# A change to a kernel

A Trainium2 kernel in raw Bass. Each change is traced through the code before it is run; then its result is given, and at the end why.

## The inputs

From the reference program:

~~~python
kernel_name = 'mk_adj_preln_d4_adj_128_f2ca2a'
~~~

The reference program's inputs, by name, type and shape:

~~~text
x: float32 [64, 256, 128]
adj: float32 [64, 256, 256]
L0_gnn_W: float32 [128, 128]
L0_gnn_b: float32 [128]
L1_gnn_att_w: float32 [256]
L1_gnn_att_b: float32 []
L2_gnn_W1: float32 [256, 128]
L2_gnn_b1: float32 [128]
L2_gnn_g1: float32 [128]
L2_gnn_be1: float32 [128]
L2_gnn_W2: float32 [256, 128]
L2_gnn_b2: float32 [128]
L2_gnn_g2: float32 [128]
L2_gnn_be2: float32 [128]
L3_gnn_ws0: float32 [128, 128]
L3_gnn_bs0: float32 [128]
L3_gnn_wd0: float32 [128, 128]
L3_gnn_bd0: float32 [128]
L3_gnn_wn0: float32 [128, 128]
L3_gnn_bn0: float32 [128]
L3_gnn_wu0: float32 [384, 128]
L3_gnn_bu0: float32 [128]
L3_gnn_ws1: float32 [128, 128]
L3_gnn_bs1: float32 [128]
L3_gnn_wd1: float32 [128, 128]
L3_gnn_bd1: float32 [128]
L3_gnn_wn1: float32 [128, 128]
L3_gnn_bn1: float32 [128]
L3_gnn_wu1: float32 [384, 128]
L3_gnn_bu1: float32 [128]
L3_gnn_ws2: float32 [256, 128]
L3_gnn_bs2: float32 [128]
L3_gnn_wd2: float32 [256, 128]
L3_gnn_bd2: float32 [128]
L3_gnn_wn2: float32 [256, 128]
L3_gnn_bn2: float32 [128]
L3_gnn_wu2: float32 [384, 128]
L3_gnn_bu2: float32 [128]
L3_gnn_ws3: float32 [384, 128]
L3_gnn_bs3: float32 [128]
L3_gnn_wd3: float32 [384, 128]
L3_gnn_bd3: float32 [128]
L3_gnn_wn3: float32 [384, 128]
L3_gnn_bn3: float32 [128]
L3_gnn_wu3: float32 [384, 128]
L3_gnn_bu3: float32 [128]
~~~

## The kernel

This version passes the check below. Parts that the changes do not touch are left out, as marked.

~~~python
from contextlib import ExitStack
import concourse.bass as bass
from concourse import mybir
P = 128
ALU = mybir.AluOpType
ACT = mybir.ActivationFunctionType
AX = mybir.AxisListType
F32 = mybir.dt.float32
BF16 = mybir.dt.bfloat16
I32 = mybir.dt.int32
U32 = mybir.dt.uint32
B, N, D = 64, 256, 128
NB = N // P
GB = 4
GROUPS = B // GB
# ... lines 16 to 21 left out
    def sb(self, name, shape, dtype=F32):
        return self.stack.enter_context(self.nc.sbuf_tensor(self.prefix + name, shape, dtype))
    def psum(self, name, shape, dtype=F32):
        return self.stack.enter_context(self.nc.psum_tensor(self.prefix + name, shape, dtype))
    def sem(self, name):
        return self.stack.enter_context(self.nc.semaphore(self.prefix + name))
def prepare(nc, w, keep):
    with ExitStack() as stack:
# ... lines 30 to 40 left out
        loaded, consts, turned, copied, folded, kept, widened, biased, stored = (
            s.sem(n) for n in ("loaded", "consts", "turned", "copied", "folded", "kept", "widened", "biased", "stored"))
# ... lines 43 to 51 left out
        def _(sp):
            n = 0
            def load(dst, src):
                sp.dma_start(dst, src).then_inc(loaded, 16)
# ... lines 56 to 75 left out
            sp.wait_ge(loaded, 16 * n)
            sp.sem_inc(stored, 1)
        ident, neg_half = keep["ident"], keep["neg_half"]
        @block.gpsimd
        def _(pool):
            nc.gpsimd.memset(ident[:], 0.0).then_inc(consts, 1)
# ... lines 82 to 90 left out
        def _(pe):
            pe.wait_ge(stored, 1)
            pe.wait_ge(consts, 4)
            def turn(i):
                if i >= 2:
                    pe.wait_ge(copied, i - 1)
                nc.tensor.transpose(ps_turn[i % 2][:, 0:P], raw[:, i, :], ident[:]).then_inc(turned, 1)
# ... lines 98 to 116 left out
        def _(act):
            for i in range(len(tiles)):
                act.wait_ge(turned, i + 1)
                if i >= 2:
                    act.wait_ge(folded, i - 1)
                nc.scalar.activation(rawT[:, i % 2, :], ps_turn[i % 2][:, 0:P], ACT.Copy).then_inc(copied, 1)
        @block.vector
        def _(dve):
            dve.wait_ge(stored, 1)
# ... lines 126 to 155 left out
RANKS = 21
SLOTS = N + 8
# ... lines 158 to 164 stand in the diff
def of(b):
    return slice(b * NB, (b + 1) * NB)
class Plan:
    def __init__(self, nc, start):
        self.nc, self.at, self.number = nc, start, 0
    def take(self, size):
        first = self.at
        self.at += -(-size // 32) * 32
        return first
    def view(self, name, shape, first, dtype=F32):
        return self.nc.alloc_sbuf_tensor_at("v_" + name, shape, dtype, offset=first)
    def sb(self, name, shape, dtype=F32):
        size = 2 if dtype == BF16 else 4
        for n in shape[1:]:
            size *= n
        return self.view(name, shape, self.take(size), dtype)
def network(nc, w, keep, out):
    with ExitStack() as stack:
        s = Scope(nc, stack, "n_")
        ident, neg_half, bc = keep["ident"], keep["neg_half"], keep["broadcast"]
        plan = Plan(nc, keep["free_from"])
# ... lines 186 to 188 left out
        adj_x = plan.sb("adj_x", [P, UNITS, N])
        adj_l3 = plan.sb("adj_l3", [P, GB, NB, N])
# ... lines 191 to 197 stand in the diff
        own = plan.sb("own", [P, UNITS, D])
        hT2 = plan.sb("hT2", [P, GB, N])
        h3 = plan.sb("h3", [P, GB, NB, D])
        W1c, b1c = keep["W1"], bc["L2_gnn_b1"]
# ... lines 202 to 208 stand in the diff
        normed = plan.sb("normed", [P, UNITS, D])
        hn = plan.sb("hn", [P, UNITS, D])
# ... lines 211 to 226 left out
        onehot = plan.view("onehot", [P, 2, NB, UNITS * P], at, BF16)
# ... lines 228 to 231 left out
        diag = [plan.view(f"diag{i}", [P, UNITS, D], at + i * UNITS * D * 4) for i in range(2)]
# ... lines 233 to 260 left out
        n_slots = plan.sb("n_slots", [1, GROUPS], I32)
# ... lines 262 to 279 left out
        names = ("consts", "w1_ready",
# ... lines 281 to 286 left out
                 "u_clipped", "artanh_ready", "sigmoid_ready", "gated", "c_ready", "s_made", "s_read", "norm2_ready",
                 "norm1_ready", "targ_ready", "th_ready", "x1_ready",
# ... lines 289 to 302 stand in the diff
        x_stored = [s.sem(f"x_stored{b}") for b in range(GB)]
        bank_a = s.psum("bank_a", [P, 2, 512])
# ... lines 305 to 311 stand in the diff
        ps_m = [t[:].rearrange("p c (u d) -> p (c u) d", d=D) for t in (bank_b, bank_c)]
        ps_s = [bank_b[:, 0], bank_b[:, 1], bank_a[:, 0], bank_a[:, 1]]
        ps_l3 = [bank_c[:, i].rearrange("p (k n) -> p k n", k=NB) for i in range(2)]
# ... lines 315 to 320 stand in the diff
        def node_terms(b):
            return ps_m[1 - b // 2][:, (b % 2) * 4:(b % 2) * 4 + 4].rearrange("p (k t) d -> p k t d", t=2)
        def wide(t):
            return t[:].rearrange("p (a d) -> p a d", a=1).broadcast_to((P, UNITS, D))
        @block.sync
        def _(sp):
            def load(dst, z, done):
                for b in range(GB):
                    sp.dma_start(dst(b), w["adj"][bass.ds(z * GB + b, 1)].rearrange(
# ... lines 330 to 332 left out
            def load_x(z):
                sp.wait_ge(sem["var0_ready"], z)
                sp.sem_inc(keep["held"], 1)
                sp.dma_start(ring[:, bass.ds((z % RING) * GB, GB)], w["x"][bass.ds(z * GB, GB)].rearrange(
                    "b (k p) d -> p b k d", p=P)).then_inc(x_in, 16)
            def load_extract(a):
# ... lines 339 to 349 stand in the diff
                    sp.wait_ge(sem["signed"], (g + 3) * (2 * UNITS))
                    sp.sem_inc(keep["held"], 1)
                    sp.wait_ge(sem["adj_turned"], (g + 3) * GB)
                    sp.sem_inc(keep["held"], 1)
                    load_l0(g + 3)
                if l3:
                    for b in range(GB):
                        sp.wait_ge(sem["x_ready"], (g - 1) * GB + (b + 1))
                        sp.sem_inc(keep["held"], 1)
                        sp.dma_start(out[bass.ds((g - 1) * GB + b, 1)].rearrange("b (k p) d -> p (b k) d", p=P),
                                     xout[:, b, :, 0]).then_inc(x_stored[b], 16)
                    if refill:
                        sp.wait_ge(sem["f_made"], g * (4 * GB))
                        sp.sem_inc(keep["held"], 1)
                        load_l3(g)
                if l0:
                    load_x(g + 3)
            load_l0(0)
            sp.dma_start(ring[:, 0:GB], w["x"][0:GB].rearrange("b (k p) d -> p b k d", p=P)).then_inc(x_in, 16)
            load_extract(0)
            load_l3(0)
            sp.wait_ge(sem["degree_ready"], 1)
            sp.wait_ge(sem["signed"], 2 * UNITS)
            sp.wait_ge(sem["adj_turned"], GB)
# ... lines 374 to 386 stand in the diff
        def _(pool):
            nc.gpsimd.memset(half[:], 0.5)
            nc.gpsimd.memset(cols[:], 0.0)
            nc.gpsimd.memset(ident16[:], 0.0)
            nc.gpsimd.memset(zero16[:], 0.0)
            nc.gpsimd.iota(node_of[:], [[P, NB]], base=0, channel_multiplier=1, allow_small_or_imprecise_dtypes=True)
# ... lines 393 to 395 left out
            nc.gpsimd.affine_select(out=ident16[:], in_=ident16[:], compare_op=ALU.not_equal, fill=1.0, base=0,
                                    pattern=[[-1, P]], channel_multiplier=1)
# ... lines 398 to 404 stand in the diff
            def layer0_powers(z_):
                pool.wait_ge(sem["var0_ready"], z_ + 1)
# ... lines 407 to 422 left out
            def slots(g):
                pool.wait_ge(sem["slots_ready"], g + 1)
                n = pool.value_load(n_slots[0:1, bass.ds(g, 1)], min_val=7, max_val=N)
                pairs = pool.snap((n + 1) // 2)
                before = pool.snap(count)
                def shift(par, steps, half_):
                    units = slice(half_ * HALF, (half_ + 1) * HALF)
# ... lines 430 to 460 stand in the diff
                    done = pool.snap(a * GB)
                    pool.wait_ge(sem["pc_ready"], a + 1)
# ... lines 463 to 478 left out
                if l1:
                    if u:
                        pool.wait_ge(sem["agg_done"], g + 1)
                        pool.sem_inc(keep["held"], 1)
# ... lines 483 to 494 left out
                if u:
                    pool.wait_ge(sem["mv3_ready"], g + 1)
                    pool.sem_inc(keep["held"], 1)
# ... lines 498 to 509 left out
            mix(-1, l3=False, u=False)
            slots(0)
            mix(0, l3=False)
            with pool.Fori(1, GROUPS - 2) as g:
                slots(g)
                mix(g)
            slots(GROUPS - 2)
            mix(GROUPS - 2, l0=False)
            slots(GROUPS - 1)
            mix(GROUPS - 1, l1=False, l0=False)
            mix(GROUPS, l1=False, l0=False, u=False)
        @block.scalar
        def _(act):
            count = act.alloc_register("before_act")
            n_pairs = act.alloc_register("pairs_act")
            kept = act.alloc_register("chunks_act")
            act.sem_inc(sem["msg_ready"], 6)
            act.sem_inc(sem["diag_ready"], 1)
            act.sem_inc(sem["index_kept"], 1)
            act.reg_mov(count, 0)
            act.reg_mov(kept, 0)
            def count_signs(z_, u):
                if u >= 1:
                    act.wait_ge(sem["signed"], (z_ * UNITS + (u - 1)) * 2 + 2)
                where = bass.ds(z_ * UNITS + u, 1)
# ... lines 535 to 539 left out
            def layer0_degrees(z_):
# ... lines 541 to 549 left out
                act.sem_inc(sem["degree_ready"], 1)
            def layer0_keep_adjT(z_, b):
                act.wait_ge(sem["adj_turned"], z_ * GB + (b + 1))
                nc.scalar.activation(adjT[:, b].rearrange("p k n -> p (k n)"), bank_a[:, b % 2], ACT.Copy)\
                    .then_inc(sem["adjT_kept"], 1)
            def layer0_keep_sums(z_):
                for i in range(2):
                    act.wait_ge(sem["sum_made"], z_ * GB + (2 * i + 2))
                    nc.scalar.activation(sumT[:, 2 * i:2 * i + 2], bank_a[:, i].rearrange("p (b n) -> p b n", b=2),
                                         ACT.Copy).then_inc(sem["sum_kept"], 1)
# ... lines 560 to 563 left out
            def squares(t, b):
# ... lines 565 to 574 left out
                nc.scalar.activation(adjT3[:, b], ps_l3[b % 2], ACT.Copy).then_inc(sem["adjT3_kept"], 1)
            def keep_sd(t, l, b):
# ... lines 577 to 579 left out
                nc.scalar.activation(sd[:, b], ps_l3[b % 2], ACT.Copy).then_inc(sem["sd_kept"], 1)
            def keep_f(t, l, b):
                act.wait_ge(sem["f_made"], t * (4 * GB) + (l * GB + b + 1))
                nc.scalar.activation(fT[:, b, L3_SLOT[l + 1]], ps_f[b % 2], ACT.Tanh,
                                     bias=keep["l3_c"][:, l:l + 1]).then_inc(sem["f_kept"], 1)
# ... lines 585 to 593 stand in the diff
                act.reg_mov(n_pairs, (n + 1) // 2)
            def keep_index():
                chunks = act.snap((act.snap(n_pairs) * 2 + P + 2) // P)
# ... lines 597 to 612 stand in the diff
                    act.wait_ge(sem["m_made"], done + (b + 1))
                    nc.scalar.activation(parts[:, of(b), 0], node_terms(b)[:, :, 0], ACT.Copy).then_inc(sem["hi_ready"], 1)
                def keep_mid(b):
                    act.wait_ge(sem["rest_ready"], done + (b + 1))
                    nc.scalar.activation(parts[:, of(b), 1], m[:, of(b)], ACT.Copy).then_inc(sem["mid_ready"], 1)
# ... lines 618 to 630 left out
            def slots(g):
                pairs = act.snap(n_pairs)
                before = act.snap(count)
                def gelu(par, steps, half_):
                    units = slice(half_ * HALF, (half_ + 1) * HALF)
                    act.wait_ge(sem["z_ready"], steps * 2 + (half_ + 1))
                    act.wait_ge(sem["summed"], steps * 2 + (half_ + 1))
# ... lines 638 to 651 stand in the diff
                        for half_ in range(2):
                            act.wait_ge(sem["z_made"], step * 2 + (half_ + 1))
# ... lines 654 to 660 stand in the diff
                        slot = act.snap(i * 2 + par)
                        act_step(par, act.snap(before + slot), slot)
                act.reg_add(count, count, pairs * 2)
                after = act.snap(count)
                gelu(0, act.snap(after - 1), 1)
# ... lines 666 to 672 stand in the diff
                    act.wait_ge(sem["cols_turned"], a * 2 + (i + 1))
                    for q in range(4):
                        ins = nc.scalar.activation(rows[0:RANKS, 2 * i:2 * i + 2, q],
                                                   bank_a[32 * q:32 * q + RANKS, i].rearrange("p (b n) -> p b n", b=2), ACT.Copy)
                    ins.then_inc(sem["rows_kept"], 1)
                def sigmoid(b):
                    act.wait_ge(sem["gate_made"], a * GB + (b + 1))
                    nc.scalar.activation(gate[:, b], bank_a[:, b % 2], ACT.Sigmoid).then_inc(sem["sigmoid_ready"], 1)
# ... lines 681 to 683 left out
                if l3:
                    for i in range(2):
                        act.wait_ge(sem["h3_turned"], t * 2 + (i + 1))
                        nc.scalar.activation(fT[:, 2 * i:2 * i + 2, 0], bank_c[:, i].rearrange("p (b n) -> p b n", b=2),
                                             ACT.Copy).then_inc(sem["h3_kept"], 1)
                if l1:
                    for i in range(2):
                        act.wait_ge(sem["h_turned"], a * GB + (2 * i + 2))
                        nc.scalar.activation(hT[:, 2 * i:2 * i + 2], bank_a[:, i].rearrange("p (b n) -> p b n", b=2),
                                             ACT.Copy).then_inc(sem["hT_kept"], 1)
                if u:
                    act.wait_ge(sem["agg_done"], g + 1)
                    nc.scalar.activation(aggT[:], ps_agg, ACT.Copy).then_inc(sem["agg_kept"], 1)
# ... lines 697 to 778 left out
                if l0:
                    signs_of(range(4, UNITS))
# ... lines 781 to 787 stand in the diff
                act.preload_act_table_set(GELU_TABLES)
                if l1:
                    start_slots(a, act.snap(count))
# ... lines 791 to 798 left out
            mix(-1, l3=False, u=False)
            slots(0)
            mix(0, l3=False)
            with act.Fori(1, GROUPS - 2) as g:
                slots(g)
                mix(g)
            slots(GROUPS - 2)
            mix(GROUPS - 2, l0=False)
            slots(GROUPS - 1)
            mix(GROUPS - 1, l1=False, l0=False)
            mix(GROUPS, l1=False, l0=False, u=False)
        @block.vector
        def _(dve):
# ... lines 812 to 815 left out
            v.memset(value[:], 0.0)
# ... lines 817 to 824 left out
            count = dve.alloc_register("before_dve")
            dve.sem_inc(sem["z_made"], 2)
            dve.reg_mov(count, 0)
            def nodes(z_):
                first = dve.snap((z_ % RING) * GB)
                return ring[:, bass.ds(first, GB)].rearrange("p b k d -> p (b k) d")
            def split(first):
                two = slice(first, first + 2)
# ... lines 833 to 845 left out
            def layer0_stats(z_):
                dve.wait_ge(x_in, z_ * 16 + 16)
                dve.sem_inc(keep["held"], 1)
# ... lines 849 to 878 left out
            def layer0_moved(z_):
# ... lines 880 to 885 left out
                dve.sem_inc(keep["held"], 1)
# ... lines 887 to 894 left out
            def needed_slots(a):
                dve.wait_ge(sem["signed"], a * (2 * UNITS) + 2 * UNITS)
                group = bass.ds(a * UNITS, UNITS)
# ... lines 898 to 902 left out
            def keep_slots(a):
# ... lines 904 to 906 left out
                v.tensor_scalar(n_slots[0:1, bass.ds(a, 1)], needed_g[:], 7.0, float(N), ALU.max, ALU.min)
                dve.drain().then_inc(sem["slots_ready"], 1)
            def take_slots(a, part_, between=None):
# ... lines 910 to 914 left out
                dve.sem_inc(keep["held"], 1)
                n = dve.value_load(n_slots[0:1, bass.ds(a, 1)], min_val=7, max_val=N)
                full = dve.snap(((n + 1) // 2 * 2 + 10) // 8 - 1)
                def eight(r, more):
# ... lines 919 to 923 left out
                    v.tensor_copy(value[:, these, bass.ds(r * 8, 8)], top[:, these])
# ... lines 925 to 928 left out
                    v.tensor_copy(index[:, these, bass.ds(r * 8, 8)], top_at[:, these])
# ... lines 930 to 933 left out
                with dve.Fori(1, full) as r:
# ... lines 935 to 946 left out
            def split_nodes(a):
                for b in range(GB):
                    dve.wait_ge(sem["hi_ready"], a * GB + (b + 1))
                    v.tensor_tensor(m[:, of(b)], node_terms(b)[:, :, 0], parts[:, of(b), 0],
                                    ALU.subtract).then_inc(sem["rest_ready"], 1)
# ... lines 952 to 960 stand in the diff
                pairs = dve.snap((n + 1) // 2)
                before = dve.snap(count)
                def normalise(par, half_):
                    for u in range(half_ * HALF, (half_ + 1) * HALF):
                        ins = v.scalar_tensor_tensor(z[par][:, u], ps_m[par][:, u], prstd[:, u:u + 1],
                                                     bc["L2_gnn_g1"][:], ALU.mult, ALU.mult)
                    ins.then_inc(sem["z_made"], 1)
                def dve_step(par, step, first=False):
                    for half_ in range(2):
                        dve.wait_ge(sem["gathered"], (step + g) * 2 + (half_ + 1))
                        for two in range(half_ * (HALF // 2), (half_ + 1) * (HALF // 2)):
                            ins = v.bn_stats(pstats[:, par, two].rearrange("p u c -> p (u c)"),
                                             ps_m[par][:, 2 * two:2 * two + 2].rearrange("p u d -> p d u"))
                        ins.then_inc(sem["stats_done"], 1)
                        if not first:
                            dve.wait_ge(sem["prstd_ready"], step + 1)
                            dve.wait_ge(sem["msg_ready"], step * 2 + (half_ + 1))
                            normalise(1 - par, half_)
                    dve.wait_ge(sem["stats_done"], step * 2 + 2)
                    v.tensor_scalar(pvar[:].rearrange("p (q u) -> p q u", u=2), pstats[:, par, :, :, 2], 1.0 / D, LN_EPS,
                                    ALU.mult, ALU.add).then_inc(sem["pvar_ready"], 1)
                    pick(dve.snap(step + g * 2 + 2), par)
                dve_step(0, before, first=True)
                dve_step(1, dve.snap(before + 1))
                with dve.Fori(1, pairs) as i:
                    for par in range(2):
                        dve_step(par, dve.snap(before + (i * 2 + par)))
                dve.reg_add(count, count, pairs * 2)
                after = dve.snap(count)
                dve.wait_ge(sem["gathered"], (after + g) * 2 + 2)
                for half_ in range(2):
                    dve.wait_ge(sem["prstd_ready"], after + 1)
                    dve.wait_ge(sem["msg_ready"], after * 2 + (half_ + 1))
                    normalise(1, half_)
            def mix(g, l1=True, l0=True, l3=True, u=True):
# ... lines 996 to 1056 left out
                def update_x():
# ... lines 1058 to 1061 left out
                    dve.sem_inc(keep["held"], 1)
# ... lines 1063 to 1112 left out
                def tangents():
# ... lines 1114 to 1138 left out
                    ins.then_inc(sem["s_read"], 1)
# ... lines 1140 to 1179 left out
                def store_output(b):
                    dve.wait_ge(sem["f_turned"], t * GB + (b + 1))
                    first = dve.snap((t % RING) * GB + b)
# ... lines 1183 to 1245 left out
                if l1:
                    move()
                    after = dve.snap(count)
                    first_ahead = dve.snap(after + a * 2)
# ... lines 1250 to 1253 left out
                if l1:
                    normalise_nodes(a)
                    pick(first_ahead, 0)
# ... lines 1257 to 1264 left out
                if l1:
                    pick(first_ahead + 1, 1)
            for piece in (layer0_stats, layer0_eps, layer0_normed, layer0_scaled, layer0_z, layer0_moved, layer0_variance):
                piece(0)
            mix(-1, l3=False, u=False)
            slots(0)
            mix(0, l3=False)
            with dve.Fori(1, GROUPS - 2) as g:
                slots(g)
                mix(g)
            slots(GROUPS - 2)
            mix(GROUPS - 2, l0=False)
            slots(GROUPS - 1)
            mix(GROUPS - 1, l1=False, l0=False)
            mix(GROUPS, l1=False, l0=False, u=False)
        @block.tensor
        def _(pe):
            pe.wait_ge(sem["consts"], 1)
            pe.wait_ge(sem["w1_ready"], 1)
            count = pe.alloc_register("before_pe")
            n_pairs = pe.alloc_register("pairs_pe")
            turned = pe.alloc_register("chunks_pe")
            pe.sem_inc(sem["summed"], 6)
            pe.reg_mov(count, 0)
            pe.reg_mov(turned, 0)
            def layer0_turn(z_, b):
# ... lines 1291 to 1293 left out
                for ki in range(NB):
                    for kj in range(NB):
                        ins = nc.tensor.transpose(bank_a[:, b % 2, kj * N + ki * P:kj * N + (ki + 1) * P],
                                                  adj_l0[:, b * NB + ki, kj * P:(kj + 1) * P], ident[:])
# ... lines 1298 to 1304 left out
            def layer0_out(z_, b):
                pe.wait_ge(sem["sum_kept"], z_ * 2 + (b // 2 + 1))
                for k in range(NB):
# ... lines 1308 to 1319 stand in the diff
                pairs = pe.snap(n_pairs)
                before = pe.snap(count)
                def gather(par, number, half_):
                    pe.wait_ge(sem["seeded"], number * 2 + (half_ + 1))
                    for u in range(half_ * HALF, (half_ + 1) * HALF):
                        b = u // NB
                        for k in range(NB):
                            for t in range(3):
                                ins = nc.tensor.matmul(ps_m[par][:, u], onehot[:, par, k, u * P:(u + 1) * P],
                                                       parts[:, b * NB + k, t], start=False, stop=False,
                                                       skip_group_check=True)
                    ins.then_inc(sem["gathered"], 1)
# ... lines 1332 to 1339 stand in the diff
                    ins.then_inc(sem["summed"], 1)
                first_ahead = pe.snap(before + g * 2)
                pe.wait_ge(sem["parts_ready"], g * GB + GB)
# ... lines 1343 to 1356 stand in the diff
                            aggregate(par, pe.snap(step - 1), half_)
                pe_step(0, before, 0, first=True)
                pe_step(1, pe.snap(before + 1), 1, second=True)
                with pe.Fori(1, pairs) as i:
                    for par in range(2):
                        slot = pe.snap(i * 2 + par)
                        pe_step(par, pe.snap(before + slot), slot)
                pe.reg_add(count, count, pairs * 2)
                after = pe.snap(count)
                for par in range(2):
                    for half_ in range(2):
                        aggregate(par, pe.snap(after + par - 1), half_)
                for b in range(2):
                    ins = nc.tensor.matmul(bank_d[:, b], zero16[:, 0:P], zero16[:], start=False, stop=True, skip_group_check=True)
                ins.then_inc(sem["agg_done"], 1)
            def mix(g, l1=True, l0=True, l3=True, u=True):
                a, z_, t = g + 1, g + 2, g - 1
                after = pe.snap(count)
                def turn_features():
                    for b in range(GB):
                        for k in range(NB):
                            ins = nc.tensor.transpose(bank_c[:, b // 2, (b % 2) * N + k * P:(b % 2) * N + (k + 1) * P],
                                                      h3[:, b, k], ident[:])
                        if b % 2:
                            ins.then_inc(sem["h3_turned"], 1)
                def turn_adjacency(b):
# ... lines 1383 to 1387 left out
                    for kr in range(NB):
                        for kc in range(NB):
                            ins = nc.tensor.transpose(ps_l3[b % 2][:, kc, kr * P:(kr + 1) * P], adj_l3[:, b, kr, kc * P:(kc + 1) * P],
                                                      ident[:])
                    ins.then_inc(sem["adj3_turned"], 1)
                def spread_norms(b):
# ... lines 1394 to 1396 left out
                    for q in range(2):
                        for k in range(NB):
                            ins = nc.tensor.transpose(ps_norms[b % 2][:, q, k * P:(k + 1) * P],
                                                      inv[:, b, q, k:k + 1].broadcast_to((P, P)), ident[:])
# ... lines 1401 to 1434 left out
                def turn_output(b):
# ... lines 1436 to 1438 left out
                    for k in range(NB):
                        ins = nc.tensor.transpose(ps_out[b % 2][:, k * P:(k + 1) * P],
                                                  fT[:, b, L3_SLOT[4], k * P:(k + 1) * P], ident[:])
                    ins.then_inc(sem["f_turned"], 1)
                def update():
                    pe.wait_ge(sem["agg_kept"], g + 1)
                    for i in range(UNITS):
                        b, k = divmod(i, NB)
                        nc.tensor.matmul(flat_agg[:, i * P:(i + 1) * P], hT2[:, b, k * P:(k + 1) * P], keep["W2"][:, 0],
                                         start=True, stop=False)
                        ins = nc.tensor.matmul(flat_agg[:, i * P:(i + 1) * P], aggT[:, b, k * P:(k + 1) * P], keep["W2"][:, 1],
# ... lines 1450 to 1458 stand in the diff
                            ins = nc.tensor.transpose(quarter(b)[:, k * P:(k + 1) * P], h[:, b * NB + k, 0:D], ident[:])
                        ins.then_inc(sem["h_turned"], 1)
                def attention():
                    if u:
                        pe.wait_ge(sem["z_made"], after * 2 + 2)
# ... lines 1464 to 1471 left out
                    nc.tensor.transpose(bank_b[0:1, 1, 0:P], needed_p[:], ident[:]).then_inc(sem["needed_turned"], 1)
                def turn_cols():
                    pe.wait_ge(sem["cols_ready"], a + 1)
                    for b in range(GB):
                        for k in range(NB):
                            ins = nc.tensor.transpose(quarter(b)[:, k * P:(k + 1) * P],
                                                      cols[:, b * NB + k].rearrange("p q c -> p (q c)"), ident[:])
                        if b % 2:
                            ins.then_inc(sem["cols_turned"], 1)
                def gate_logits(b):
# ... lines 1482 to 1484 left out
                    for kj in range(NB):
                        ins = nc.tensor.matmul(bank_a[:, b % 2, kj * N:(kj + 1) * N], rows[0:RANKS, b, 2, kj * P:(kj + 1) * P],
# ... lines 1487 to 1499 left out
                def support(b):
                    if b < 2:
                        pe.wait_ge(sem["index_kept"], pe.snap(turned) + 1)
# ... lines 1503 to 1513 left out
                def load_slots():
                    pe.wait_ge(sem["slots_ready"], a + 1)
                    n = pe.value_load(n_slots[0:1, bass.ds(a, 1)], min_val=7, max_val=N)
                    pe.reg_mov(n_pairs, (n + 1) // 2)
                def turn_index():
                    pe.wait_ge(sem["pair_read"], a * GB + GB)
                    pe.wait_ge(sem["index_ready"], a + 1)
                    chunks = pe.snap((pe.snap(n_pairs) * 2 + P + 2) // P)
                    first = pe.snap(turned)
                    with pe.Fori(0, chunks) as c:
                        pe.wait_ge(sem["index_kept"], first + c + 1)
                        for i in range(UNITS):
                            ins = nc.tensor.matmul(ps_index[:, i * P:(i + 1) * P], index[:, i, bass.ds(c * P, P)], ident16[:],
# ... lines 1527 to 1544 stand in the diff
                    pe.wait_ge(sem["h2_kept"], a + 1)
                    if l3:
                        pe.wait_ge(sem["sd_kept"], (t + 1) * (4 * GB))
# ... lines 1548 to 1561 left out
                if u or l3:
                    pe.wait_ge(sem["z_made"], after * 2 + 2)
# ... lines 1564 to 1639 left out
                    for b in range(GB):
                        support(b)
# ... lines 1642 to 1649 stand in the diff
                if l1:
                    start_slots()
# ... lines 1652 to 1665 left out
            mix(-1, l3=False, u=False)
            slots(0)
            mix(0, l3=False)
            with pe.Fori(1, GROUPS - 2) as g:
                slots(g)
                mix(g)
            slots(GROUPS - 2)
            mix(GROUPS - 2, l0=False)
            slots(GROUPS - 1)
            mix(GROUPS - 1, l1=False, l0=False)
            mix(GROUPS, l1=False, l0=False, u=False)
def build(nc, w, out):
    with ExitStack() as stack:
# ... lines 1679 to 1681 left out
        keep = {
            "ident": s.sb("ident", [P, P]), "neg_half": s.sb("neg_half", [P, 16]),
            "ones16": s.sb("ones16", [P, P], BF16),
            "broadcast": bc,
            "held": s.sem("held"),
# ... lines 1687 to 1697 left out
def kernel(**inputs):
# ... lines 1699 to 1703 left out
    for name in INPUTS:
# ... lines 1705 to 1708 left out
        w[name] = nc.dram_tensor("in_" + name, a.shape, mybir.dt.from_np(a.dtype), kind="ExternalInput").ap()
# ... lines 1710 to 1712 left out
~~~

## The check

Each version is built for the chip and then run in the instruction-level simulator with its race detector on. The run must end, and the outputs must be finite and agree with the reference within bounds. A version can fail by a data race, a semaphore race, a deadlock, NaN or inf, wrong values, a read of memory that it has not written, or a refusal by the build. The simulator fills memory that was never written with NaN and refuses most reads of bytes that still belong to an earlier tile. The race detector takes semaphore waits and drains, with what follows from them, as order. Queue order serves between TensorE's matmuls and transposes, except in the row-tile case below; on another engine it does not order a compute instruction's write after an earlier compute instruction's read, whatever the distance. It also counts as data races, when nothing orders them, two engines on one PSUM bank and 32-partition quadrant, reads included; two matmuls from different row tiles of one tiling mode into one bank and quadrant; and two Pool instructions in which different Q7 cores both read or both write the same 16 partitions, the cores being counted from each operand's start partition. A wait on an engine's compute instruction covers its earlier compute instructions. Most reads of SBUF or PSUM bytes last written under another tensor's name are refused, padding included.

## Change 1, to the kernel above

~~~diff
--- before.py
+++ after.py
@@ -158,7 +158,6 @@
 CHUNKS = -(-SLOTS // P)
 UNITS = GB * NB
 HALF = UNITS // 2
-BY_ACT = 6
 LOWEST = -3.4028235e38
 RING = 4
 L3_SLOT = (0, 1, 2, 2, 2)
@@ -191,7 +190,7 @@
         cols = plan.sb("cols", [P, UNITS, 4, 32])
         sign_sums = plan.sb("sign_sums", [P, 2, B * NB])
         value = plan.sb("value", [P, UNITS, SLOTS])
-        indexT = plan.sb("indexT", [P, CHUNKS, UNITS * P], BF16)
+        indexT = plan.sb("indexT", [P, UNITS * P], BF16)
         at = plan.take(UNITS * 3 * P * 2)
         parts = plan.view("parts", [P, UNITS, 3, D], at, BF16)
         index = plan.view("index", [P, UNITS, CHUNKS * P], at, BF16)
@@ -202,7 +201,7 @@
         ident16 = plan.sb("ident16", [P, P], BF16)
         zero16 = plan.sb("zero16", [P, 4 * P], BF16)
         node_of = plan.sb("node_of", [P, NB])
-        spread = plan.sb("spread", [P, UNITS * P], BF16)
+        spread = plan.sb("spread", [P, 2, UNITS * P], BF16)
         junk = plan.sb("junk", [P, 2, N], BF16)
         signs = junk
         junk3 = plan.sb("junk3", [P, 2, N], BF16)
@@ -289,14 +288,16 @@
                  "index_cleared", "needed_ready", "needed_turned", "slots_ready", "index_ready", "index_turned", "index_kept",
                  "nvar_ready", "nrstd_ready", "normed_ready", "h2_turned", "h2_kept", "m_made", "own_ready", "hi_ready",
                  "rest_ready", "mid_ready", "parts_ready", "bits_set", "seeded",
-                 "spread_made", "spread_kept", "onehot_ready", "gathered", "stats_done", "pvar_ready", "prstd_ready",
-                 "diag_ready", "diag2_ready", "summed", "z_made", "z_ready", "msg_ready", "agg_done", "agg_kept",
+                 "onehot_ready", "gathered", "stats_done", "pvar_ready", "prstd_ready",
+                 "diag_ready", "summed", "z_made", "z_ready", "msg_ready", "agg_done", "agg_kept",
                  "upd_made", "upd_read", "upd_var_ready", "upd_rstd_ready", "upd_scaled", "upd_shifted", "x2_ready",
                  "mv3_ready", "var3_ready", "rstd3_ready", "h3_ready", "h3_turned", "h3_kept", "adj3_turned",
                  "adjT3_kept", "row_squared", "col_squared", "summed3", "clamped3", "inv_ready", "norms_spread",
                  "scaled3", "sd_made", "sd_kept", "f_made", "f_kept", "f_turned", "x_ready")
         sem = {n: s.sem(n) for n in names}
         x_in = s.sem("x_in")
+        index_stored = s.sem("index_stored")
+        spread_in = [s.sem(f"spread_in{i}") for i in range(2)]
         adj_in = [s.sem(f"adj_in{b}") for b in range(GB)]
         adjx_in = [s.sem(f"adjx_in{b}") for b in range(GB)]
         adj3_in = [s.sem(f"adj3_in{b}") for b in range(GB)]
@@ -305,7 +306,6 @@
         bank_b = s.psum("bank_b", [P, 2, 512])
         bank_c = s.psum("bank_c", [P, 2, 512])
         bank_d = s.psum("bank_d", [P, 2, 512])
-        ps_spread = bank_a[:].rearrange("p c n -> p (c n)")
         flat_agg = bank_d[:].rearrange("p c n -> p (c n)")
         ps_agg = flat_agg.rearrange("p (b n) -> p b n", b=GB)
         ps_index = bank_b[:].rearrange("p c n -> p (c n)")
@@ -315,6 +315,7 @@
         ps_norms = [bank_d[:, i].rearrange("p (k n) -> p k n", k=NB) for i in range(2)]
         ps_f = [bank_d[:, i, 0:N] for i in range(2)]
         ps_out = [bank_d[:, i, N:2 * N] for i in range(2)]
+        slot_rows = nc.dram_tensor("slot_rows", (CHUNKS * P, UNITS * P), BF16, kind="Internal").ap()
         block = stack.enter_context(nc.Block())
         def quarter(b):
             return bank_a[:, b // 2, (b % 2) * N:(b % 2) * N + N]
@@ -339,11 +340,49 @@
                 load(lambda b: adj_x[:, of(b)], a, adjx_in)
             def load_l3(t):
                 load(lambda b: adj_l3[:, b], t, adj3_in)
-            def mix(g, extract=True, l0=True, l3=True, refill=True):
+            n_pairs = sp.alloc_register("pairs_sp")
+            count = sp.alloc_register("before_sp")
+            stored = sp.alloc_register("chunks_sp")
+            sp.reg_mov(count, 0)
+            sp.reg_mov(stored, 0)
+            sp.sem_inc(index_stored, 16)
+            def spread_out(slot, par):
+                sp.dma_start(spread[:, par], slot_rows[bass.ds(slot, 1)].broadcast_to((P, UNITS * P)))\
+                    .then_inc(spread_in[par], 16)
+            def first_spreads(a):
+                sp.wait_ge(sem["slots_ready"], a + 1)
+                sp.sem_inc(keep["held"], 1)
+                n = sp.value_load(n_slots[0:1, bass.ds(a, 1)], min_val=7, max_val=N)
+                sp.reg_mov(n_pairs, (n + 1) // 2)
+                chunks = sp.snap((sp.snap(n_pairs) * 2 + P + 2) // P)
+                first = sp.snap(stored)
+                with sp.Fori(0, chunks) as c:
+                    sp.wait_ge(sem["index_kept"], first + c + 2)
+                    sp.sem_inc(keep["held"], 1)
+                    sp.dma_start(slot_rows[bass.ds(c * P, P)], indexT[:]).then_inc(index_stored, 16)
+                sp.reg_add(stored, stored, chunks)
+                sp.wait_ge(index_stored, sp.snap(stored) * 16 + 16)
+                sp.sem_inc(keep["held"], 1)
+                sp.wait_ge(sem["onehot_ready"], sp.snap(count) + (a * 2 + 1))
+                sp.sem_inc(keep["held"], 1)
+                for par in range(2):
+                    spread_out(par, par)
+            def slots(a):
+                pairs = sp.snap(n_pairs)
+                before = sp.snap(sp.snap(count) + a * 2)
+                with sp.Fori(1, pairs + 1) as i:
+                    for par in range(2):
+                        sp.wait_ge(sem["onehot_ready"], before + (i * 2 + par))
+                        sp.sem_inc(keep["held"], 1)
+                        spread_out(i * 2 + par, par)
+                sp.reg_add(count, count, pairs * 2)
+            def mix(g, extract=True, l0=True, l3=True, refill=True, l1=True):
                 if extract:
                     sp.wait_ge(sem["index_ready"], g + 2)
                     sp.sem_inc(keep["held"], 1)
                     load_extract(g + 2)
+                if l1:
+                    first_spreads(g + 1)
                 if l0:
                     sp.wait_ge(sem["degree_ready"], g + 3)
                     sp.sem_inc(keep["held"], 1)
@@ -374,13 +413,18 @@
             load_l0(1)
             load_x(1)
             mix(-1, l3=False)
+            slots(0)
             mix(0, l3=False)
+            slots(1)
             with sp.Fori(1, GROUPS - 3) as g:
                 mix(g)
+                slots(g + 1)
             mix(GROUPS - 3, l0=False)
+            slots(GROUPS - 2)
             mix(GROUPS - 2, extract=False, l0=False)
-            mix(GROUPS - 1, extract=False, l0=False)
-            mix(GROUPS, extract=False, l0=False, refill=False)
+            slots(GROUPS - 1)
+            mix(GROUPS - 1, extract=False, l0=False, l1=False)
+            mix(GROUPS, extract=False, l0=False, refill=False, l1=False)
             for b in range(GB):
                 sp.wait_ge(x_stored[b], 16 * GROUPS)
         @block.gpsimd
@@ -398,7 +442,6 @@
             pool.drain().then_inc(sem["consts"], 1)
             minus_half = neg_half[:, 0:UNITS]
             count = pool.alloc_register("before_pool")
-            pool.sem_inc(sem["diag2_ready"], 1)
             pool.sem_inc(sem["prstd_ready"], 1)
             pool.sem_inc(sem["z_ready"], 2)
             pool.reg_mov(count, 0)
@@ -430,31 +473,22 @@
                     pool.wait_ge(sem["z_made"], steps * 2 + (half_ + 1))
                     nc.gpsimd.tensor_tensor(z[par][:, units], z[par][:, units], wide(bc["L2_gnn_be1"])[:, units],
                                             ALU.add).then_inc(sem["z_ready"], 1)
-                def diagonals(par, steps, slot):
-                    pool.wait_ge(sem["summed"], steps * 2 + 2)
-                    for u in range(BY_ACT, UNITS):
-                        ins = nc.gpsimd.tensor_tensor(diag[par][:, u], ident[:],
-                                                      value[:, u, bass.ds(slot, 1)].broadcast_to((P, P)), ALU.mult)
-                    ins.then_inc(sem["diag2_ready"], 1)
-                def pool_step(par, step, slot, first=False):
+                def pool_step(par, step, first=False):
                     if not first:
                         shift(1 - par, step, 0)
                     pool.wait_ge(sem["pvar_ready"], step + 1)
                     nc.gpsimd.tensor_tensor(prstd[:], pvar[:], minus_half, ALU.pow).then_inc(sem["prstd_ready"], 1)
                     if not first:
                         shift(1 - par, step, 1)
-                        diagonals(1 - par, step, slot - 1)
-                pool_step(0, before, 0, first=True)
-                pool_step(1, pool.snap(before + 1), 1)
+                pool_step(0, before, first=True)
+                pool_step(1, pool.snap(before + 1))
                 with pool.Fori(1, pairs) as i:
                     for par in range(2):
-                        slot = pool.snap(i * 2 + par)
-                        pool_step(par, pool.snap(before + slot), slot)
+                        pool_step(par, pool.snap(before + (i * 2 + par)))
                 pool.reg_add(count, count, pairs * 2)
                 after = pool.snap(count)
                 shift(1, after, 0)
                 shift(1, after, 1)
-                diagonals(1, after, pool.snap(pairs * 2 - 1))
             def mix(g, l1=True, l0=True, l3=True, u=True):
                 a, z_, t = g + 1, g + 2, g - 1
                 if l1:
@@ -585,9 +619,6 @@
             def seed(par, half_):
                 units = slice(half_ * HALF, (half_ + 1) * HALF)
                 nc.scalar.activation(ps_m[par][:, units], own[:, units], ACT.Copy).then_inc(sem["seeded"], 1)
-            def keep_spread(g, ahead):
-                act.wait_ge(sem["spread_made"], ahead + (g + 1))
-                nc.scalar.activation(spread[:], ps_spread, ACT.Copy).then_inc(sem["spread_kept"], 1)
             def load_slots(a):
                 act.wait_ge(sem["slots_ready"], a + 1)
                 n = act.value_load(n_slots[0:1, bass.ds(a, 1)], min_val=7, max_val=N)
@@ -597,16 +628,13 @@
                 first = act.snap(kept)
                 with act.Fori(0, chunks) as c:
                     act.wait_ge(sem["index_turned"], first + c + 1)
-                    nc.scalar.activation(indexT[:, bass.ds(c, 1)].rearrange("p a n -> p (a n)"), ps_index,
-                                         ACT.Copy).then_inc(sem["index_kept"], 1)
+                    act.wait_ge(index_stored, (first + c) * 16 + 16)
+                    nc.scalar.activation(indexT[:], ps_index, ACT.Copy).then_inc(sem["index_kept"], 1)
                 act.reg_add(kept, kept, chunks)
             def start_slots(g, before):
-                first_ahead = act.snap(before + g * 2)
                 act.wait_ge(sem["h2_turned"], g + 1)
                 nc.scalar.activation(hT2[:], ps_m[0].rearrange("p (b k) d -> p b (k d)", b=GB), ACT.Relu)\
                     .then_inc(sem["h2_kept"], 1)
-                act.wait_ge(sem["onehot_ready"], first_ahead + 1)
-                keep_spread(g, first_ahead + 1)
             def split_m(a):
                 done = act.snap(a * GB)
                 def keep_hi(b):
@@ -638,14 +666,11 @@
                     nc.scalar.activation(msg[par][:, units], z[par][:, units], ACT.Gelu).then_inc(sem["msg_ready"], 1)
                 def diagonals(par, steps, slot):
                     act.wait_ge(sem["summed"], steps * 2 + 2)
-                    for u in range(BY_ACT):
+                    for u in range(UNITS):
                         ins = nc.scalar.activation(diag[par][:, u], ident[:], ACT.Copy,
                                                    scale=value[:, u, bass.ds(slot, 1)])
                     ins.then_inc(sem["diag_ready"], 1)
                 def act_step(par, step, slot, first=False, second=False):
-                    ahead = act.snap(step + g * 2 + 2)
-                    act.wait_ge(sem["onehot_ready"], ahead)
-                    keep_spread(g, ahead)
                     if not (first or second):
                         gelu(par, act.snap(step - 1), 1)
                     if not first:
@@ -654,7 +679,6 @@
                             seed(1 - par, half_)
                         gelu(1 - par, step, 0)
                         diagonals(1 - par, step, slot - 1)
-                act_step(0, before, 0, first=True)
                 act_step(1, act.snap(before + 1), 1, second=True)
                 with act.Fori(1, pairs) as i:
                     for par in range(2):
@@ -666,7 +690,6 @@
                 gelu(1, after, 0)
                 diagonals(1, after, act.snap(pairs * 2 - 1))
                 gelu(1, after, 1)
-                act.wait_ge(sem["onehot_ready"], after + (g * 2 + 2))
             def mix(g, l1=True, l0=True, l3=True, u=True):
                 a, z_, t = g + 1, g + 2, g - 1
                 def keep_rows(i):
@@ -781,7 +804,6 @@
                 if l1:
                     act.wait_ge(sem["targ_ready"], a + 1)
                     nc.scalar.activation(small["th"][:], small["targ"][:], ACT.Tanh).then_inc(sem["th_ready"], 1)
-                    keep_spread(a, act.snap(act.snap(count) + a * 2))
                 if l3:
                     for b in range(GB):
                         keep_f(t, 3, b)
@@ -952,9 +974,9 @@
                     v.tensor_tensor(own[:, of(b)], node_terms(b)[:, :, 1], b1c[:].rearrange(
                         "p (a d) -> p a d", a=1).broadcast_to((P, NB, D)), ALU.add).then_inc(sem["own_ready"], 1)
             def pick(ahead, par):
-                dve.wait_ge(sem["spread_kept"], ahead + 1)
+                dve.wait_ge(spread_in[par], (ahead + (2 - par)) * 8)
                 for k in range(NB):
-                    ins = v.tensor_scalar(onehot[:, par, k], spread[:], node_of[:, k:k + 1], None, ALU.is_equal)
+                    ins = v.tensor_scalar(onehot[:, par, k], spread[:, par], node_of[:, k:k + 1], None, ALU.is_equal)
                 ins.then_inc(sem["onehot_ready"], 1)
             def slots(g):
                 n = dve.value_load(n_slots[0:1, bass.ds(g, 1)], min_val=7, max_val=N)
@@ -1308,12 +1330,6 @@
                     ins = nc.tensor.matmul(quarter(b)[:, k * P:(k + 1) * P], sumT[:, b, k * P:(k + 1) * P], keep["W0"][:],
                                            start=True, stop=True)
                 ins.then_inc(sem["out_made"], 1)
-            def spread_out(slot):
-                for c in range(2):
-                    ins = nc.tensor.matmul(bank_a[:, c], ident16[:, bass.ds(slot % P, 1)].broadcast_to((P, P)),
-                                           indexT[:, bass.ds(slot // P, 1), c * 512:(c + 1) * 512].rearrange("p a n -> p (a n)"),
-                                           start=True, stop=True)
-                ins.then_inc(sem["spread_made"], 1)
             def slots(g):
                 for b in range(2):
                     nc.tensor.matmul(bank_d[:, b], zero16[:, 0:P], zero16[:], start=True, stop=False, skip_group_check=True)
@@ -1332,8 +1348,6 @@
                 def aggregate(par, steps, half_):
                     pe.wait_ge(sem["msg_ready"], steps * 2 + (half_ + 5))
                     pe.wait_ge(sem["diag_ready"], steps + 1)
-                    if half_ == 1:
-                        pe.wait_ge(sem["diag2_ready"], steps + 1)
                     for u in range(half_ * HALF, (half_ + 1) * HALF):
                         ins = nc.tensor.matmul(ps_agg[:, u // NB, (u % NB) * P:(u % NB + 1) * P], msg[par][:, u], diag[par][:, u],
                                                start=False, stop=False, skip_group_check=True)
@@ -1343,14 +1357,10 @@
                 pe.wait_ge(sem["onehot_ready"], first_ahead + 1)
                 for half_ in range(2):
                     gather(0, pe.snap(before + g), half_)
-                pe.wait_ge(sem["spread_kept"], first_ahead + 2)
-                spread_out(2)
                 def pe_step(par, step, slot, first=False, second=False):
                     ahead = pe.snap(step + g * 2 + 2)
                     pe.wait_ge(sem["onehot_ready"], ahead)
                     gather(1 - par, pe.snap(step + g + 1), 0)
-                    pe.wait_ge(sem["spread_kept"], ahead + 1)
-                    spread_out(slot + 3)
                     gather(1 - par, pe.snap(step + g + 1), 1)
                     if not (first or second):
                         for half_ in range(2):
@@ -1450,9 +1460,6 @@
                                                start=False, stop=True)
                     ins.then_inc(sem["upd_made"], 1)
                 def turn_h():
-                    if u:
-                        pe.wait_ge(sem["spread_kept"], after + (g + 1) * 2)
-                        pe.wait_ge(sem["spread_made"], after + (g + 1) * 3)
                     for b in range(GB):
                         pe.wait_ge(sem["h_ready"], a * GB + (b + 1))
                         for k in range(NB):
@@ -1527,18 +1534,12 @@
                                                    start=True, stop=True)
                         ins.then_inc(sem["index_turned"], 1)
                     pe.reg_add(turned, turned, chunks)
-                def first_spread():
-                    pe.wait_ge(sem["s_read"], a + 1)
-                    pe.wait_ge(sem["index_kept"], pe.snap(turned) + 1)
-                    spread_out(0)
                 def start_slots():
                     first_ahead = pe.snap(after + a * 2)
                     pe.wait_ge(sem["normed_ready"], a + 1)
                     for i in range(UNITS):
                         ins = nc.tensor.transpose(ps_m[0][:, i], normed[:, i], ident[:])
                     ins.then_inc(sem["h2_turned"], 1)
-                    pe.wait_ge(sem["spread_kept"], first_ahead + 1)
-                    spread_out(1)
                     if l3:
                         turn_output(0)
                         turn_output(1)
@@ -1642,8 +1643,6 @@
                 if l3:
                     l3_sd(3, 2)
                     l3_sd(3, 3)
-                if l1:
-                    first_spread()
                 if l3:
                     for b in range(GB):
                         l3_f(3, b)
~~~

### Trace

1. The hunks in order.
 - `BY_ACT` goes; `indexT` becomes one chunk, `[P, UNITS * P]` BF16; `spread` gains a parity axis.
 - Semaphores `spread_made`, `spread_kept` and `diag2_ready` go; `index_stored` and `spread_in[0..1]` arrive.
 - `ps_spread` (bank_a) goes; DRAM tensor `slot_rows` `(CHUNKS*P, UNITS*P)` arrives.
 - SP gains three registers, `spread_out`, `first_spreads` and `slots`, called among its mixes.
 - Pool loses `diagonals`; ACT now makes all 8 diagonals.
 - ACT loses `keep_spread` with its waits on `onehot_ready`; `keep_index` waits on `index_stored`.
 - DVE `pick` waits on `spread_in[par]` and reads `spread[:, par]`.
 - PE loses `spread_out`, `first_spread`, the `diag2_ready` wait and the two waits in `turn_h`.

2. Space. `indexT` was CHUNKS × 1024 × 2 bytes per partition. With SLOTS = 264, CHUNKS = 3, so 6144 bytes become 2048. `spread` grows from 2048 to 4096 bytes. The net is 2048 bytes fewer.

3. Index path, group 0. ACT starts `index_kept` at 1 and SP starts `index_stored` at 16.
 - At c = 0, ACT waits `index_stored >= 16`, copies `ps_index` into `indexT`, and raises `index_kept` to 2.
 - SP waits `first + c + 2` = 2, stores rows 0..127, and raises `index_stored` to 32.
 - At c = 1, ACT waits for 32, so the store has finished reading `indexT` before it is overwritten.
 - Only one store is in flight at a time, so its count cannot be met by parts of two DMAs. The Trainium skill on DMA engines says only the full 16 shows that all data landed, and each wait here is a full multiple.
 - After the loop SP waits `stored*16 + 16`: with two chunks 48, which is 16 + 32. The DRAM rows are therefore complete before any broadcast reads them.

4. Row coverage. A group picks slots 0 to 2·pairs + 1. `chunks = (2*pairs + 130) // 128` is the ceiling of (2·pairs + 3)/128, so at least 2·pairs + 3 rows are written. For pairs = 4, chunks = 1 and 10 rows are needed of 128. For pairs = 128, chunks = 3 and 258 rows are needed of 384. No unwritten row is read.

5. Count of `spread_in`. A group gives two spreads in `first_spreads` and `pairs` per parity in `slots`, so pairs + 1 per parity.
 - `pick(first_ahead, 0)` in group 0 waits (0 + 2)·8 = 16.
 - `pick(first_ahead + 1, 1)` waits (1 + 1)·8 = 16.
 - In `dve_step(0, before)` ahead = 2 and the wait is 32; for parity 1, ahead = 3 and the wait is 32.
 - With pairs = 4 the last picks are ahead = 8 and 9, each waiting 80 = 5·16, which matches pairs + 1 spreads. Group 1 begins at ahead = 8 + 2 = 10 and waits 96. The consumer side is consistent.

6. Is the first spread of a group allowed to start? SP runs `sp.wait_ge(sem["onehot_ready"], sp.snap(count) + (a * 2 + 1))`. For a = 0, count = 0 and the target is 1. The printed increment of `onehot_ready` is at the end of `pick`, one per call. The first `pick(0, 0)` begins with a wait on `spread_in[0] >= 16`. The increments of `spread_in[0]` come only from `spread_out`, which follows SP's wait. So SP waits for pick 0 and pick 0 waits for SP.

7. Could an unprinted starting increment of `onehot_ready` supply that 1? DVE's opening lines 817-824 are left out, so the question is tested against the passing code.
 - Old ACT: `act.wait_ge(sem["onehot_ready"], first_ahead + 1)`, then `keep_spread(g, first_ahead + 1)` overwrote the single `spread` that pick `first_ahead` reads. For that overwrite to be ordered, first_ahead + 1 must mean that this pick is done. Picks before the group number exactly first_ahead (2·pairs in `slots` plus two in `mix`, per group).
 - PE: `pe.wait_ge(sem["onehot_ready"], first_ahead + 1)` stands before `gather(0, ...)`, which reads `onehot[:, 0]` from that same pick. With one extra increment that wait alone would not keep PE from reading it while DVE was still writing.
 - The closing ACT wait, `after + (g * 2 + 2)`, equals the number of all picks through group g.
 All three fit a semaphore that starts at 0. An extra 1 would have left a data race in the version that passes the detector.

8. Does the SP loop in `slots` fit the same base? Slot s waits base + s: at i = 1, par = 0, the target is base + 2, meaning picks 0 and 1 are done. The reuse of buffer 0 needs only pick 0, so this is stricter than required. Neither pick 0 nor pick 1 needs spread 2, hence no cycle arises there. At the last trip i = pairs, targets base + 2·pairs and base + 2·pairs + 1 are likewise reachable. The circular target is only the one in `first_spreads`, where base + 1 exceeds what precedes the group by one.

9. Can anything let DVE get past? `pick` has one wait and no other route to `onehot_ready`. SP is a single stream, and its `slots(0)` calls come after `first_spreads(0)`. In `mix(-1)` SP calls `first_spreads(0)` before its later loads, so it stops there. DVE stops in `mix(-1)` at `pick(first_ahead, 0)`; PE then stops in `slots(0)` at `onehot_ready >= 1`, and ACT and Pool run out of inputs soon after.

10. Remaining places, briefly.
 - Diagonals: ACT waits `summed >= steps*2 + 2` before all 8 units, and `aggregate` waits `diag_ready >= steps + 1`, which covers what `diag2_ready` covered.
 - The `scale` operand is a [P, 1] column, legal on ScalarE.
 - `first_spread` carried a wait on `s_read` before writing bank_a; that writer is gone with it, and `start_slots` keeps `normed_ready` before writing bank_b.
 - `turn_h` loses waits that covered `ps_spread` in bank_a. They applied only `if u`, thus not in `mix(-1)`, where execution already stops. Other bank_a readers in later mixes lie partly in left-out lines.
 - Broadcasting one DRAM row to 128 partitions repeats a source only, which the Trainium skill on DMA engines permits, and its 128-wide outer dimension is not a short one.

11. Weighing. The wait in `first_spreads` is certain on every schedule and is reached in the prologue, before any steady-state hazard in `turn_h` could matter. The printed code before it is ordered in steps 3 and 4. The forecast is a circular wait between SP (`onehot_ready >= 1`) and DVE (`spread_in[0] >= 16`), so the run should not end.

Verdict before the run: it deadlocks (chance of passing: 4 in 100).

### Result

The version deadlocked.

~~~text
DeadlockException: Deadlock detected!
simulate(): machine quiescent with 35 timeline(s) still parked — deadlock:
  core 0 I-1429: parked on SemWait { wait: SyncWait { sync_type: semaphore, id: 180, ant_name: Some("n_mid_ready"), wait_mode: sem_ge_imm, wait_value: Some(1), wait_reg: None }, receive_overhead_ns: 8 }
  core 0 I-2312: parked on SemWait { wait: SyncWait { sync_type: semaphore, id: 179, ant_name: Some("n_rest_ready"), wait_mode: sem_ge_imm, wait_value: Some(1), wait_reg: None }, receive_overhead_ns: 8 }
  core 0 I-5605: parked on SemWait { wait: SyncWait { sync_type: semaphore, id: 226, ant_name: Some("n_spread_in0"), wait_mode: sem_ge_reg, wait_value: None, wait_reg: Some("DVE_tmp_5602") }, receive_overhead_ns: 7 }
[cut]
~~~

## Trying a fix

Step 6 of the trace found this fault. The message's I-5605 is parked on n_spread_in0, the wait of `pick` on DVE. In `first_spreads` the term `(a * 2 + 1)` asks for one pick beyond the `count + a * 2` that precede the group.

~~~diff
--- before.py
+++ after.py
@@ -364,5 +364,5 @@
                 sp.wait_ge(index_stored, sp.snap(stored) * 16 + 16)
                 sp.sem_inc(keep["held"], 1)
-                sp.wait_ge(sem["onehot_ready"], sp.snap(count) + (a * 2 + 1))
+                sp.wait_ge(sem["onehot_ready"], sp.snap(sp.snap(count) + a * 2))
                 sp.sem_inc(keep["held"], 1)
                 for par in range(2):
~~~

The target is now the number of picks before the group: 0 for group 0, 10 for group 1 if pairs is 4. Both halves of `spread` are then free, and no pick of the new group is asked for. The loop in `slots` needs no change. The risk lies in what the deadlock hid: an order that the removed waits in `turn_h` or `start_slots` gave, or the Pool's part of `diag` moved to ACT, where left-out lines matter. That is likely covered by other waits. Chance of passing: 74 in 100.

The patched version passed the check.

The run confirms that the patched version ends and agrees with the reference; it was not run on a chip. The patch cures the fault and keeps the whole change. One wait serves both halves, so the first half also waits for the last earlier pick, which it does not need. The loop in `slots` is likewise one pick stricter than reuse requires. That other waits cover the removed ones was a guess at left-out lines, and no run tested a hunk alone.

## Why change 1 failed

The rule comes from the code: two waits that each need the other's increment never pass, and a wait that protects a reused buffer may count only the uses that came before. Before the change PE and ACT filled `spread`, and ACT waited for `onehot_ready` before each later call of `keep_spread`. Before the first copy of a group, in `mix`, stood only the wait that closed the `slots` before it, `after + (g * 2 + 2)`, which asks for the picks of the earlier groups alone, as the patched wait does.

A chip would hang too; the Trainium skill on debugging hangs lists unsatisfiable semaphore waits as a cause. Not run there.

The trace in hindsight. The forecast was right, and by the real cause. Step 6 decided it; step 7 excluded a starting increment from the old waits, although lines 817-824 are left out. The deadlock bears it out: with one extra increment at the start, the wait for 1 would have passed.

Step 9 is false in "PE then stops in `slots(0)` at `onehot_ready >= 1`". Before that wait PE executes `pe.wait_ge(sem["parts_ready"], g * GB + GB)`, target 4, and the message shows waits for 1 on `rest_ready` and `mid_ready` still parked, so PE likely stops there or earlier.

Step 10 left later readers of bank_a open; the patched version keeps `turn_h` without its two waits and passed, so the check found no race there.

To carry over. When a producer of a double buffer gets a wait for the consumer's earlier uses, run the first fill of each group by hand: the target must count only uses that can finish without that fill, not the use that the fill itself feeds.
